# A change to a kernel

A Trainium2 kernel in raw Bass. Each change is traced through the code before it is run; then its result is given, and at the end why.

## The inputs

From the reference program:

~~~python
kernel_name = 'mk_macaron_d1_jaxref_r8_c6a4de'
~~~

The reference program's inputs, by name, type and shape:

~~~text
L0_attn_x: float32 [8, 1024, 128]
L0_attn_Wq: float32 [128, 128]
L0_attn_Wk: float32 [128, 128]
L0_attn_Wv: float32 [128, 128]
L0_attn_Wo: float32 [128, 128]
L0_attn_bo: float32 [128]
L0_ffn_Wg: float32 [8, 128, 512]
L0_ffn_Wu: float32 [8, 128, 512]
L0_ffn_Wd: float32 [8, 512, 128]
~~~

## The kernel

This version passes the check below. Parts that the changes do not touch are left out, as marked.

~~~python
from collections import defaultdict
from contextlib import ExitStack
import concourse.bass as bass
from concourse import mybir
P = 128
F32 = mybir.dt.float32
F16 = mybir.dt.float16
BF16 = mybir.dt.bfloat16
I32 = mybir.dt.int32
ALU = mybir.AluOpType
ACT = mybir.ActivationFunctionType
AX = mybir.AxisListType
LN_EPS = 1e-5
ATT_EPS = 1e-5
HEADS = 16
W_EXP = 4
MIN_EXP = 40
H_EXP = 2 * (7 + W_EXP + 1) - 15
SQUARE_EXP = 20
F_EXP = 14
D_EXP = 8
F_H_EXP = 2 * (F_EXP + 4) - 15
EXP_MASK = 0x7F800000
LAG = 4
ATT_STEP = 102
NORM_LEAD = 15
OWED = {-3: 1, -2: 2, -1: 3, 0: 4, 1: 1, 2: -1, 3: -1, 4: -1, 5: -1}
QUIET = range(-4, 1)
TURNED = 8
SPARE = 680
ROWS_FROM = 20
def macaron_program(nc, x_d, wq_d, wk_d, wv_d, wo_d, bo_d, wg_d, wu_d, wd_d, out_d):
    B, L, E = x_d.shape
    X, _, FF = wg_d.shape
    D = E // HEADS
    T = 512
    TT = T // P
    BB = L // T
    NB = B * BB
    SL = FF // P
    NC = X * SL
    NP = 4
    CUTS = (0, SL, 2 * SL, 4 * SL, NC)
    NZ = len(CUTS) - 1
    assert E == P and BB == 2 and FF % P == 0 and L % T == 0 and X % NP == 0
    MAXIMA = [(1, "root_power", 3), (2, "root_unscale", 3), (2, "root_scale", 3), (3, "group_scales", 1), (3, "w_max", (0, 2)), (2, "w_max", (2, 1)), (7, "w_scale", 4), (8, "w_max", (1, 2)), (9, "w_max", (2, 2)),
              (11, "w_scale", 5), (16, "w_max", (0, 3)),
              (17, "w_max", (0, 4)), (18, "w_max", (1, 3)), (20, "w_max", (1, 4)), (21, "w_max", (2, 3)),
              (22, "w_max", (2, 4)), (22, "w_rows", 6), (25, "w_scale", 6), (40, "h_scales", 0)]
    WARM = (9, 1, 1)
    SPREADS = [(3, 3), (5, 4), (11, 5), (25, 6)]
    LATE = {("g", 1): 3, ("u", 1): 4, ("d", 1): 9, ("g", 2): 12, ("u", 2): 13, ("g", 3): 15, ("u", 3): 16, ("d", 2): 17}
    VECTOR_LOW = {(w, x): SL * x + (16 if x >= 4 else 8) + v for w, v in (("g", -5), ("u", -4), ("d", 1)) for x in range(4 - (w == "d"), X)}
    VECTOR_LOW.update({("g", 2): 13, ("u", 2): 14, ("d", 2): 19, ("g", 1): 4, ("u", 1): 5})
    order = [(1, 0), (1, 1), (1, 2), (1, 3), (2, 0), (1, 4), (2, 1), (1, 5), (2, 2), (1, 6), (1, 7)]
    order += [(2, b) for b in range(3, B)]
    segs = [(f, b * BB + j) for f, b in order for j in range(BB)]
    seg_of = {fb: s for s, fb in enumerate(segs)}
    NS = len(segs)
    NU = NS * NC
    parts = [(s, CUTS[z], CUTS[z + 1]) for z in range(NZ) for s in range(2)] + [(s, 0, NC) for s in range(2, NS - 1)]
    parts += [(NS - 1, 0, ROWS_FROM), (NS - 1, ROWS_FROM, NC)]
    units = [(s, c) for s, c0, c1 in parts for c in range(c0, c1)]
    starts, ends_at, u = [], [], 0
    for s, c0, c1 in parts:
        starts.append(u)
        u += c1 - c0
        ends_at.append(u)
    seg_end = {s: u for (s, _, _), u in zip(parts, ends_at)}
    NE = len(parts)
    R0 = 2 * NZ - 2
    NF, N_ALL = seg_end[0], seg_end[1]
    assert B == 8 and len(seg_of) == 2 * NB
    pe_at, act_at, dve_at, pool_at, sp_at = (defaultdict(list) for _ in range(5))
    load, pair, held = defaultdict(int), {}, {}
    def room(t, n):
        share = {t: min(n, SPARE - load[t])}
        if share[t] < min(n, 192):
            return None
        while sum(share.values()) < n:
            t += 1
            share[t] = min(n - sum(share.values()), SPARE)
            if load[t] + share[t] > SPARE:
                return None
        return share
# ... lines 86 to 98 left out
    def gpsimd(t, kind, i, units):
        while any(t + k in pair for k in range(units)):
            t += 1
        pair.update({t + k: "pool" for k in range(units)})
        pool_at[t].append((kind, i))
        return t + units
    def take(t, kind, i, then=None):
        while t in held or t + 1 in held or (then and room(t + 1, T + 64) is None):
            t += 1
        held[t] = held[t + 1] = (kind, i)
        pe_at[t].append((kind, i))
        if then:
            vector(t + 1, then, i, T + 64)
        return t
    normed = {"": 0, "att_": 0}
    def layer_norm(t, i, of):
        t = vector(t, of + "stats", i, SPARE)
        t = vector(t, of + "aggr", i, SPARE // 2)
        pool_at[t].append((of + "rstd", i))
        t = max(t + 2, normed[of])
        for j in range(TT):
            act_at[t + j].append((of + "norm", TT * i + j))
        act_at[t + TT].append((of + "hi", i))
        t = gpsimd(t + TT + 1, of + "lo", i, 1)
        sp_at[t].append((of + "T", i))
        normed[of] = t
        return t + 1
    evacs = []
    def results(t, e):
        evacs.append((t - 1, "down", e))
        t = vector(t, "turn", e, T + 64)
        sp_at[t].append(("turn_out", e))
        pool_at[t + 3].append(("resid", e))
        return t + 6
    load.update({t: -(T + 64) for t in range(NF)})
    def first_use(x):
        return units.index((0, SL * x))
# ... lines 136 to 153 left out
    def blocks_of(b):
        return range(b * BB, (b + 1) * BB)
# ... lines 156 to 212 left out
        for half in range(2):
# ... lines 214 to 216 left out
        for half in range(2):
# ... lines 218 to 262 left out
    FIRST, LAST = -1, NU + LAG + 8
# ... lines 264 to 269 left out
    down_in, made = defaultdict(list), 0
# ... lines 271 to 282 left out
    with ExitStack() as ctx:
        def sb(name, shape, dt=F32):
            return ctx.enter_context(nc.sbuf_tensor(name, shape, dt))
        wg_hi, wg_lo = sb("wg_hi", [P, NC * P], F16), sb("wg_lo", [P, NC * P], F16)
        wu_hi, wu_lo = sb("wu_hi", [P, NC * P], F16), sb("wu_lo", [P, NC * P], F16)
        wd_hi, wd_lo = sb("wd_hi", [P, NC * P], F16), sb("wd_lo", [P, NC * P], F16)
        x_tok = sb("x_tok", [P, NB * TT, E])
        n_raw = NC * P
        NR = 3
# ... lines 292 to 294 left out
        raw_g, raw_u, raw_d = (arena[:, i * n_raw:(i + 1) * n_raw] for i in range(3))
# ... lines 296 to 303 left out
        def ring(name, i):
            return part[name][:, i % NR * L:(i % NR + 1) * L]
        NHF = 4
        def h_sb(n):
            return arena[:, 3 * n_raw + n % NHF * T:3 * n_raw + (n % NHF + 1) * T]
        silu_sb = sb("silu_sb", [P, 3, T])
        NH = 8
# ... lines 311 to 313 left out
        NX = 2
        xn, xa = sb("xn", [P, NX, 2, T], F16), sb("xa", [P, BB, 2, T], F16)
        xn_hi, xn_lo, xa_hi, xa_lo = xn[:, :, 0, :], xn[:, :, 1, :], xa[:, :, 0, :], xa[:, :, 1, :]
        xn_tok = sb("xn_tok", [P, 2, T])
        half_tok = sb("half_tok", [P, 4, 2, T], F16)
        stats = sb("stats", [P, 4, TT, 6])
# ... lines 320 to 323 left out
        ident, ones = sb("ident", [P, P]), sb("ones", [P, P])
# ... lines 325 to 332 left out
        def col(i):
            return scal[:, i:i + 1]
        def cells(j, k, m=1):
            return scal[:, 16 * j + k:16 * j + k + m]
        amax_row, amax_all, pow2, scale, unscale = ([cells(j, k) for k in range(16)] for j in range(5))
        G, U, DN, Q, K, V, O = (0, 3, 6, 9), (1, 4, 7, 10), (2, 5, 8, 11), 12, 13, 14, 15
        def zone(x):
            return sum(SL * x >= cut for cut in CUTS[1:-1])
# ... lines 341 to 343 left out
        def group(n):
            return sum(units[n][1] >= cut for cut in CUTS[1:-1])
        raw_of = (raw_g, raw_u, raw_d)
        PIECES = [(0, 1), (1, 2), (2, 4), (4, 6), (6, 8)]
        def piece(w, i):
            a, b = PIECES[i]
            return raw_of[w][:, a * FF:b * FF]
        psum = [ctx.enter_context(nc.psum_tensor(f"bank{i}", [P, T], F32)) for i in range(8)]
        NG, NUP = 3, 3
        gate_ps, up_ps, down_ps, misc_ps = psum[0:3], psum[3:6], psum[6], psum[7]
        rep_d = nc.dram_tensor("rep_scratch", (B, 2, P, L), F32, kind="Internal").ap()
        term_d = nc.dram_tensor("term_scratch", (B, D, P, P), F32, kind="Internal").ap()
        turn_d = nc.dram_tensor("turn_scratch", (NE + NB, T, E), F32, kind="Internal").ap()
        rden_d = nc.dram_tensor("rden_scratch", (B, HEADS, L), F32, kind="Internal").ap()
        sems = {}
        def sem(name):
            if name not in sems:
                sems[name] = ctx.enter_context(nc.semaphore(name))
            return sems[name]
        x_rows = x_d.rearrange("b l e -> (b l) e")
        out_rows = out_d.rearrange("b l e -> (b l) e")
        def block_rows(rows, blk):
            return rows[blk * T:(blk + 1) * T, :].rearrange("(t p) e -> p t e", p=P)
        def x_block(blk):
            return x_tok[:, blk * TT:(blk + 1) * TT, :]
        def x_flat(blk):
            return x_block(blk).rearrange("p t e -> p (t e)")
        def cols(j, n=T):
            return slice(j * n, (j + 1) * n)
        def by_vector(w, x):
            return x == 0 or (w, x) in VECTOR_LOW
        def low_of(w, x):
            return sem(f"w{w}_lo" if by_vector(w, x) else f"w{w}_lo_pool")
        def low_count(w, x):
            return sum(by_vector(w, y) == by_vector(w, x) for y in range(x + 1))
        SPREAD = [(0, 1), (1, 1), (2, 1), (3, 2), (5, 1), (6, 3), (9, 3)]
        NROOT = 4
        def scaled_by(w, z):
            return "gud".index(w) + 1 if z == 0 else z + 3 + (w == "d" or z > 1)
        def top_half(j):
            return amax_row[j].bitcast(BF16)[:, 1:2].to_broadcast([P, P])
        def added(r):
            return 16 * (r // D * (D - 1) + r % D)
        block = ctx.enter_context(nc.Block())
        @block.sync
        def _(sp):
            def load_x(blk):
                sp.dma_start(x_block(blk), block_rows(x_rows, blk)).then_inc(sem(f"x_in{blk}"), 16)
            def turn_out(kind, i, to):
                sp.wait_ge(sem("turn"), evac[kind, i])
                for k in range(P // Q32):
                    sp.dma_start(turn_d[to, :, cols(k, Q32)].rearrange("(s p) n -> p s n", p=Q32),
                                 turn_sb[cols(k, Q32), :].rearrange("p (s n) -> p s n", n=Q32)
                                 ).then_inc(sem("turn_out"), 16)
            load_x(0)
            def load_w(w, i):
                pair = slice(*PIECES[i])
                if w < 2:
                    sp.dma_start(piece(w, i).rearrange("p (x f) -> p x f", f=FF),
                                 (wg_d, wu_d)[w][pair, :, :].rearrange("x e f -> e x f")).then_inc(sem(f"w{w}_in{i}"), 16)
                else:
                    sp.dma_start(piece(w, i).rearrange("p (c e) -> p c e", e=E),
                                 wd_d[pair, :, :].rearrange("x (j p) e -> p (x j) e", p=P)).then_inc(sem(f"w{w}_in{i}"), 16)
# ... lines 407 to 491 left out
        def _(pe):
            def take_turn(kind, i):
                before = turn[kind, i] - 1
                if before >= 0:
                    was, k = turns[before]
                    pe.wait_ge(sem(consumer[was]), k + 1)
            def spread(i):
                k, m = SPREAD[i]
                if i < NROOT:
                    pe.wait_ge(sem("w_square"), k + m)
                elif i < NROOT + 2:
                    pe.wait_ge(sem("w_max"), 3 * (i - NROOT) + 1)
                else:
                    pe.wait_ge(sem("w_row"), 1)
                if i >= NROOT:
                    take_turn("spread", i)
                elif i:
                    pe.wait_ge(sem("root_power"), i)
                for j in range(m):
                    if i < NROOT:
                        made = pe.matmul(misc_ps[:, k + j:k + j + 1], ones_half[:, :], amax_row[k + j].bitcast(BF16)[:, 1:2], start=True, stop=True)
                        continue
                    made = pe.matmul(misc_ps[:, cols(j, P)], top_half(k + j), ident_half[:, :], start=True, stop=True)
                made.then_inc(sem("spread"), 1)
            def norm_T(s):
                if s:
                    pe.wait_ge(sem("lo_first"), 1)
                    pe.wait_ge(sem("norm_late"), 6)
                for t in range(TT):
                    if s == 0:
                        pe.wait_ge(sem(("norm", "norm_late")[t // 2]), t % 2 + 1)
                    made = pe.transpose(down_ps[:, cols(t, P)], xn_tok[:, 0, cols(t, P)], ident[:, :])
                made.then_inc(sem("norm_T"), 1)
            def firsts():
                pe.wait_ge(sem("xn_hi"), 1)
                for n in range(NG):
                    if n == 0:
                        pe.wait_ge(sem("wg_first"), 1)
                    elif n == NG - 1:
                        pe.wait_ge(sem("wg_hi"), 1)
                    pe.matmul(gate_ps[n][:, :], wg_hi[:, cols(n, P)], xn_hi[:, 0, :], start=True, stop=False)
                spread(1)
                pe.wait_ge(sem("wg_lo"), 1)
                for n in range(NG):
                    pe.matmul(gate_ps[n][:, :], wg_lo[:, cols(n, P)], xn_hi[:, 0, :], start=False, stop=False)
                spread(2)
                pe.wait_ge(sem("lo_first"), 1)
                for n in range(NG):
                    pe.matmul(gate_ps[n][:, :], wg_hi[:, cols(n, P)], xn_lo[:, 0, :], start=False, stop=True).then_inc(sem("gate"), 1)
                for n in range(NG):
                    if n == 0:
                        pe.wait_ge(sem("wu_first"), 1)
                    elif n == NG - 1:
                        pe.wait_ge(sem("wu_hi"), 1)
                    pe.matmul(up_ps[n][:, :], wu_hi[:, cols(n, P)], xn_hi[:, 0, :], start=True, stop=False)
                    pe.matmul(up_ps[n][:, :], wu_hi[:, cols(n, P)], xn_lo[:, 0, :], start=False, stop=False)
                norm_T(1)
                pe.wait_ge(sem("wu_lo"), 1)
                for n in range(NG):
                    pe.matmul(up_ps[n][:, :], wu_lo[:, cols(n, P)], xn_hi[:, 0, :], start=False, stop=True).then_inc(sem("up"), 1)
            def gate_high(n):
                s, c = units[n]
                i, bank = s % NX, gate_ps[n % NG]
                if c == 0:
                    pe.wait_ge(sem("lo_first"), 2) if s == 1 else pe.wait_ge(sem(f"xn_T{i}"), 16 * (s // NX))
                if s == 0 and c % SL == 0:
                    pe.wait_ge(sem("wg_hi"), c // SL + 1)
                if n >= NG:
                    pe.wait_ge(sem("silu"), n - NG + 1)
                pe.matmul(bank[:, :], wg_hi[:, cols(c, P)], xn_hi[:, i, :], start=True, stop=False)
                pe.matmul(bank[:, :], wg_hi[:, cols(c, P)], xn_lo[:, i, :], start=False, stop=False)
            def gate_low(n):
                s, c = units[n]
                if s == 0 and c % SL == 0:
                    pe.wait_ge(low_of("g", c // SL), low_count("g", c // SL))
                pe.matmul(gate_ps[n % NG][:, :], wg_lo[:, cols(c, P)], xn_hi[:, s % NX, :], start=False, stop=True
                          ).then_inc(sem("gate"), 1)
            def up(n):
                s, c = units[n]
                i, bank = s % NX, up_ps[n % NUP]
                if s == 0 and c % SL == 0:
                    pe.wait_ge(sem("wu_hi"), c // SL + 1)
                if n >= NF + NUP:
                    pe.wait_ge(sem("h_lo"), n - NUP - NF + 1)
                elif n >= NUP:
                    pe.wait_ge(sem("h"), n - NUP + 1)
                pe.matmul(bank[:, :], wu_hi[:, cols(c, P)], xn_hi[:, i, :], start=True, stop=False)
                pe.matmul(bank[:, :], wu_hi[:, cols(c, P)], xn_lo[:, i, :], start=False, stop=False)
                if s == 0 and c % SL == 0:
                    pe.wait_ge(low_of("u", c // SL), low_count("u", c // SL))
                pe.matmul(bank[:, :], wu_lo[:, cols(c, P)], xn_hi[:, i, :], start=False, stop=True).then_inc(sem("up"), 1)
            def down(n):
                s, c = units[n]
                i = n % NH
                pe.wait_ge(sem("h_lo"), n - NF + 1) if n >= NF else pe.wait_ge(sem("h_lo_first"), n + 1)
                if s == 0 and c % SL == 0:
                    pe.wait_ge(sem("wd_hi"), c // SL + 1)
                if n == 0:
                    pe.wait_ge(sem("lo_first"), 2)
                if n and n in starts:
                    k = starts.index(n)
                    pe.wait_ge(sem("down_add"), k) if k <= 2 * NZ else pe.wait_ge(sem("down_evac"), k - 2 * NZ)
                first, last = n in starts, n + 1 in ends_at
                if n >= starts[-1]:
# ... lines 596 to 606 left out
                if s == 0 and c % SL == 0:
                    pe.wait_ge(low_of("d", c // SL), low_count("d", c // SL))
                pe.matmul(down_ps[:, :], wd_lo[:, cols(c, P)], h_hi[:, i, :], start=False, stop=last
                          ).then_inc(sem("down"), 1)
            def down_rows(n, half):
                c, i = units[n][1], n % NH
                first, last = n in starts, n + 1 in ends_at
                for t in (2 * half, 2 * half + 1):
                    out = (misc_ps, down_ps)[half][:, cols(t, P)]
                    pe.matmul(out, h_hi[:, i, cols(t, P)], wd_hi[:, cols(c, P)],
                              start=first and t % 2 == 0, stop=False)
                    pe.matmul(out, h_lo[:, i, cols(t, P)], wd_hi[:, cols(c, P)], start=False, stop=False)
                    made = pe.matmul(out, h_hi[:, i, cols(t, P)], wd_lo[:, cols(c, P)], start=False, stop=last and t % 2 == 1)
                return made
            def project(w, j):
                pe.matmul(misc_ps[:, :], watt_hi[w], xa_hi[:, j, :], start=True, stop=False)
                pe.matmul(misc_ps[:, :], watt_hi[w], xa_lo[:, j, :], start=False, stop=False)
                return pe.matmul(misc_ps[:, :], watt_lo[w], xa_hi[:, j, :], start=False, stop=True)
            def idle(k):
                for _ in range(k):
                    pe.matmul(gate_ps[0][:, 0:P], ones[:, :], ones[:, :], start=True, stop=True)
            pe.wait_ge(sem("pool_half"), 1)
            idle(WARM[0])
            pe.wait_ge(sem("pool_const"), 1)
            spread(0)
            idle(WARM[1])
            norm_T(0)
            idle(WARM[2])
            firsts()
            for n in range(FIRST, LAST):
                if NG <= n < NU:
                    gate_high(n)
                    gate_low(n)
                if NG <= n < NU:
                    up(n)
                for kind, i in pe_at[n]:
                    if kind == "spread":
                        spread(i)
                for i in down_in[n]:
                    down(i)
                for kind, i in pe_at[n]:
                    if kind == "norm_T":
                        norm_T(i)
                    elif kind == "proj_k":
                        pe.wait_ge(sem(f"xa_T{i % BB}"), 16 * (i // BB + 1))
                        pe.wait_ge(sem("watt_turned"), 16)
                        take_turn(kind, i)
                        project(1, i % BB).then_inc(sem("proj_k"), 1)
                    elif kind == "proj_q":
                        take_turn(kind, i)
                        project(0, i % BB).then_inc(sem("proj_q"), 1)
                    elif kind == "proj_v":
                        take_turn(kind, i)
                        project(2, i % BB).then_inc(sem("proj_v"), 1)
                    elif kind == "wo":
                        pe.wait_ge(sem("out_lo"), i // BB + 1)
                        take_turn(kind, i)
                        j = cols(i % BB)
# ... lines 665 to 675 left out
        def _(act):
            def norm(blk, t, k, out, of=0):
                act.activation(xn_tok[:, of, cols(t, P)], x_tok[:, blk * TT + t, :], ACT.Identity,
                               bias=shift[:, k, t:t + 1], scale=rstd[:, k, t:t + 1]).then_inc(sem(out), 1)
            def weight_high(w, hi, raw, of, x):
                z = zone(x)
                act.wait_ge(sem("w_scale"), scaled_by(w, z))
                act.activation(hi[:, cols(x, FF)], raw[:, cols(x, FF)], ACT.Copy, scale=scale[of[z]]
                               ).then_inc(sem(f"w{w}_hi"), 1)
                if not by_vector(w, x):
                    act.activation(raw[:, cols(x, FF)], raw[:, cols(x, FF)], ACT.Copy, scale=scale[of[z]]
                                   ).then_inc(sem(f"w{w}_scaled"), 1)
            def square(j):
                x, w = divmod(j, 3)
                act.wait_ge(sem(f"w{w}_in{x}"), 16)
                if j:
                    act.wait_ge(sem("w_square"), j)
                act.activation(down_sb[:, :], raw_of[w][:, cols(x, FF)], ACT.Square, scale=2.0 ** -SQUARE_EXP,
                               accum_out=amax_row[j]).then_inc(sem("w_square"), 1)
            def silu(n):
                act.wait_ge(sem("gate"), n + 1)
                if n >= 3:
                    act.wait_ge(sem("h"), n - 2)
                act.activation(silu_sb[:, n % 3, :], gate_ps[n % NG][:, :], ACT.Silu, scale=unscale[G[group(n)]]
                               ).then_inc(sem("silu"), 1)
            def high(n):
                act.wait_ge(sem("h"), n + 1)
                if n >= NH:
                    act.wait_ge(sem("down"), n - NH + 1)
                act.activation(h_hi[:, n % NH, :], up_ps[n % NUP][:, :] if n >= NF else h_sb(n), ACT.Copy).then_inc(sem("h_hi"), 1)
            def down_evac(e):
                act.wait_ge(sem("down"), ends_at[e])
                act.wait_ge(sem("turn"), evac["down", e] - 1)
                act.wait_ge(sem("out_scale"), NZ + 1)
                act.activation(down_sb[:, :], down_ps[:, :], ACT.Copy, scale=out_scale[NZ]).then_inc(sem("down_evac"), 1)
            act.wait_ge(sem("pool_half"), 1)
            act.activation(warm[:, :], minus_half[:, :], ACT.Silu)
            square(G[0])
            act.wait_ge(sem("shift"), 1)
            for t in range(2):
                norm(0, t, 0, "norm")
            act.wait_ge(sem("w_scale"), 1)
            j = cols(1, FF // 2)
            act.activation(wg_hi[:, j], raw_g[:, j], ACT.Copy, scale=scale[G[0]]).then_inc(sem("wg_hi"), 1)
            act.wait_ge(sem("norm_T"), 1)
            act.activation(xn_hi[:, 0, :], down_ps[:, :], ACT.Copy).then_inc(sem("xn_hi"), 1)
            square(U[0])
            square(DN[0])
            act.wait_ge(sem("w_scale"), 2)
            for half, made in ((0, "wu_first"), (1, "wu_hi")):
                j = cols(half, FF // 2)
                act.activation(wu_hi[:, j], raw_u[:, j], ACT.Copy, scale=scale[U[0]]).then_inc(sem(made), 1)
            weight_high("d", wd_hi, raw_d, DN, 0)
            silu(0)
            silu(1)
            square(G[1])
            act.wait_ge(sem("norm_T"), 2)
            act.activation(xn_hi[:, 1, :], down_ps[:, :], ACT.Copy).then_inc(sem("xn_hi"), 1)
            square(U[1])
            silu(2)
            for n in range(FIRST, LAST):
                if n - LAG in ends_at[2 * NZ:-1]:
                    down_evac(ends_at.index(n - LAG))
                if 3 <= n < NU:
                    silu(n)
                if 0 <= n - 1 < NU:
                    high(n - 1)
                for kind, i in act_at[n]:
                    if kind == "wg_hi":
                        weight_high("g", wg_hi, raw_g, G, i)
                    elif kind == "wu_hi":
                        weight_high("u", wu_hi, raw_u, U, i)
                    elif kind == "wd_hi":
                        weight_high("d", wd_hi, raw_d, DN, i)
                    elif kind == "norm":
                        k, t = divmod(i, TT)
                        if t == 0:
                            act.wait_ge(sem("shift"), k)
                            act.wait_ge(sem("lo"), k - 2) if k > 2 else act.wait_ge(sem("norm_T"), k)
                        norm(segs[k][1], t, k % 2, "norm")
                    elif kind == "hi":
                        act.wait_ge(sem("norm"), TT * (i - 1) + 2)
                        if i >= 4:
                            act.wait_ge(sem(f"xn_T{i % NX}"), 16 * ((i - 2) // NX))
                        act.activation(half_tok[:, i % 2, 0, :], xn_tok[:, 0, :], ACT.Copy).then_inc(sem("hi"), 1)
                    elif kind == "att_norm":
                        a, t = divmod(i, TT)
# ... lines 763 to 767 left out
                    elif kind == "att_hi":
                        act.wait_ge(sem("att_norm"), TT * (i + 1))
                        if i >= BB:
                            act.wait_ge(sem(f"xa_T{i % BB}"), 16 * (i // BB))
                        act.activation(half_tok[:, 2 + i % 2, 0, :], xn_tok[:, 1, :], ACT.Copy).then_inc(sem("att_hi"), 1)
                    elif kind == "k_evac":
                        b, j = divmod(i, BB)
# ... lines 775 to 779 left out
                        act.activation(ka[:, cols(j)], misc_ps[:, :], ACT.Copy, scale=unscale[K])
                        act.activation(kl[:, cols(j)], misc_ps[:, :], ACT.Relu, scale=unscale[K]).then_inc(sem("k_evac"), 1)
                    elif kind == "q_evac":
                        b, j = divmod(i, BB)
# ... lines 784 to 787 left out
                        act.activation(qa[:, cols(j)], misc_ps[:, :], ACT.Copy, scale=unscale[Q])
                        act.activation(ql[:, cols(j)], misc_ps[:, :], ACT.Relu, scale=unscale[Q]).then_inc(sem("q_evac"), 1)
                    elif kind == "v_evac":
                        b, j = divmod(i, BB)
                        act.wait_ge(sem("proj_v"), i + 1)
                        if b > 1:
                            act.wait_ge(sem("k_v"), BB * D * (b - 1))
                        act.activation(v_T[:, cols(b % 2 * BB + j)], misc_ps[:, :], ACT.Copy).then_inc(sem("v_evac"), 1)
                    elif kind == "out_hi":
                        act.wait_ge(sem("att_out"), BB * (i // BB + 1))
                        j = cols(i % BB)
                        act.activation(out_hi[:, j], num[:, j], ACT.Copy).then_inc(sem("out_hi"), 1)
                    elif kind == "wo_evac":
                        act.wait_ge(sem("wo"), i + 1)
# ... lines 802 to 820 left out
        def _(dve):
            def norm_stats(blk, k, out):
                for t in range(TT):
                    made = dve.bn_stats(stats[:, k, t, :], x_tok[:, blk * TT + t, :])
                made.then_inc(sem(out), 1)
            def norm_aggr(k, done, value, out):
                dve.wait_ge(sem(done), value)
                for t in range(TT):
                    made = dve.bn_aggr(mean_var[:, k, t, :], stats[:, k, t, :])
                made.then_inc(sem(out), 1)
            def piece_max(w, i, to):
                dve.wait_ge(sem(f"w{w}_in{i}"), 16)
                dve.tensor_reduce(to, piece(w, i), AX.X, ALU.max, apply_absolute_value=True).then_inc(sem("w_max"), 1)
            def norm_eps(blk, part, value):
                dve.wait_ge(sem("mean_lead"), value)
                dve.tensor_scalar(var_eps[:, blk, part], mean_var[:, blk, part, 1], LN_EPS, None, ALU.add).then_inc(sem("eps_lead"), 1)
            def norm_shift():
                dve.wait_ge(sem("rstd_lead"), 1)
                dve.scalar_tensor_tensor(shift[:, 0, 0:2], mean_var[:, 0, 0:2, 0], -1.0, rstd[:, 0, 0:2],
                                         ALU.mult, ALU.mult).then_inc(sem("shift"), 1)
            def norm_late(blk, t):
                dve.wait_ge(sem("rstd_lead"), 2 * blk + t // 2 + 1)
                if blk:
                    dve.wait_ge(sem("norm_T"), 1)
                dve.tensor_scalar(xn_tok[:, 0, cols(t, P)], x_tok[:, blk * TT + t, :], mean_var[:, blk, t, 0:1],
                                  rstd[:, blk, t:t + 1], ALU.subtract, ALU.mult).then_inc(sem("norm_late"), 1)
            def lead_stats(blk, t):
                return dve.bn_stats(stats[:, blk, t, :], x_tok[:, blk * TT + t, :])
            def lead_aggr(blk, t):
                return dve.bn_aggr(mean_var[:, blk, t, :], stats[:, blk, t, :])
            def row_maxima(i):
                k, m = SPREAD[i]
                dve.wait_ge(sem("w_max"), 10)
                dve.tensor_reduce(cells(0, k, m), amax_part[:, :, :], AX.X, ALU.max).then_inc(sem("w_row"), 1)
            def root_power(i):
                k, m = SPREAD[i]
                dve.wait_ge(sem("spread"), i + 1)
                for j in range(m):
                    made = dve.tensor_scalar(pow2[k + j].bitcast(I32), misc_ps[:, k + j:k + j + 1].bitcast(I32), 24, 23,
                                             ALU.logical_shift_right, ALU.logical_shift_left)
                made.then_inc(sem("root_power"), 1)
            def root_unscale(i):
                k, m = SPREAD[i]
                dve.wait_ge(sem("root_power"), i + 1)
                for j in range(k, k + m):
                    made = dve.tensor_scalar(unscale[j], pow2[j], 2.0 ** -124, 2.0 ** (64 + SQUARE_EXP - F_EXP), ALU.max, ALU.mult)
                made.then_inc(sem("root_unscale"), 1)
            def root_scale(i):
                k, m = SPREAD[i]
                dve.wait_ge(sem("root_unscale"), i + 1)
                dve.reciprocal(cells(3, k, m), cells(4, k, m)).then_inc(sem("w_scale"), 1)
            def take_scale(k, m, out):
                made = dve.tensor_reduce(cells(1, k, m), misc_ps[:, 0:m * P].rearrange("p (m q) -> p m q", q=P), AX.X, ALU.max)
                made.then_inc(sem("scale_step"), 1)
                chain["scale"] += 1
                dve.wait_ge(sem("scale_step"), chain["scale"])
                for j in range(k, k + m):
                    made = dve.tensor_scalar(pow2[j].bitcast(I32), amax_all[j].bitcast(I32), EXP_MASK, None, ALU.bitwise_and)
                made.then_inc(sem("scale_step"), 1)
                chain["scale"] += 1
                dve.wait_ge(sem("scale_step"), chain["scale"])
                for j in range(k, k + m):
                    made = dve.tensor_scalar(unscale[j], pow2[j], 2.0 ** -MIN_EXP, 2.0 ** -(D_EXP if j == DN[1] else W_EXP), ALU.max, ALU.mult)
                made.then_inc(sem("scale_step"), 1)
                chain["scale"] += 1
                dve.wait_ge(sem("scale_step"), chain["scale"])
                dve.reciprocal(cells(3, k, m), cells(4, k, m)).then_inc(sem(out), 1)
            def weight_scale(i):
                dve.wait_ge(sem("spread"), i + 1)
                take_scale(*SPREAD[i], "w_scale")
            def group_scales(z):
                dve.wait_ge(sem("w_scale"), scaled_by("u", z))
                exp = F_H_EXP if z < 2 else H_EXP
                dve.tensor_scalar(h_first[z], scale[G[z]], 2.0 ** -exp, None, ALU.mult)
                dve.tensor_scalar(gu_unscale[z], unscale[G[z]], unscale[U[z]], 0.5 * 2.0 ** exp, ALU.mult, ALU.mult
                                  ).then_inc(sem("h_first"), 1)
            def group_out(z):
                dve.wait_ge(sem("w_scale"), scaled_by("d", z))
                dve.wait_ge(sem("h_first"), z + 1)
                dve.tensor_scalar(out_scale[z], gu_unscale[z], unscale[DN[z]], None, ALU.mult).then_inc(sem("out_scale"), 1)
            def weight_low(w, hi, lo, raw, of, x):
                dve.wait_ge(sem(f"w{w}_hi"), x + 1)
                dve.scalar_tensor_tensor(lo[:, cols(x, FF)], raw[:, cols(x, FF)], scale[of[zone(x)]], hi[:, cols(x, FF)],
                                         ALU.mult, ALU.subtract).then_inc(low_of(w, x), 1)
            def h(n):
                dve.wait_ge(sem("silu"), n + 1)
                dve.wait_ge(sem("up"), n + 1)
                if n in starts[0:2 * NZ:2]:
                    dve.wait_ge(sem("h_first"), group(n) + 1)
                elif n == N_ALL:
                    dve.wait_ge(sem("h_scales"), 1)
                if NHF <= n < NF:
                    dve.wait_ge(sem("h_lo_first"), n - NHF + 1)
                dve.scalar_tensor_tensor(up_ps[n % NUP][:, :] if n >= NF else h_sb(n), silu_sb[:, n % 3, :],
                                         (h_scale if n >= N_ALL else h_first)[group(n)],
                                         up_ps[n % NUP][:, :],
                                         ALU.mult, ALU.mult).then_inc(sem("h"), 1)
            def low(n):
                dve.wait_ge(sem("h_hi"), n + 1)
                dve.tensor_tensor(h_lo[:, n % NH, :], up_ps[n % NUP][:, :], h_hi[:, n % NH, :], ALU.subtract
                                  ).then_inc(sem("h_lo"), 1)
            def down_add(e):
# ... lines 923 to 926 left out
                if z == 0:
                    dve.wait_ge(sem("wu_hi"), 1)
                    dve.tensor_scalar(total, down_ps[:, :], out_scale[z], None, ALU.mult).then_inc(sem("down_add"), 1)
                    return
                dve.wait_ge(sem("down_add"), e - 1)
# ... lines 932 to 935 left out
                dve.scalar_tensor_tensor(down_sb[:, :] if e >= R0 else total, down_ps[:, :], out_scale[z], total,
                                         ALU.mult, ALU.add).then_inc(sem("down_add"), 1)
            def turn_squares(kind, i):
                if evac[kind, i] > 1:
                    dve.wait_ge(sem("turn_out"), 16 * (P // Q32) * (evac[kind, i] - 1))
                dve.transpose(turn_sb[:, :], down_sb[:, :]).then_inc(sem("turn"), 1)
            chain = {"scale": 0}
            dve.wait_ge(sem("x_in0"), 16)
            lead_stats(0, 0)
            lead_stats(0, 1).then_inc(sem("stats_lead"), 1)
            lead_stats(0, 2)
            dve.wait_ge(sem("stats_lead"), 1)
            lead_aggr(0, 0)
            lead_aggr(0, 1).then_inc(sem("mean_lead"), 1)
            lead_stats(0, 3).then_inc(sem("stats"), 1)
            norm_eps(0, slice(0, 2), 1)
            dve.wait_ge(sem("stats"), 1)
            lead_aggr(0, 2)
            lead_aggr(0, 3).then_inc(sem("mean_lead"), 1)
            norm_eps(0, slice(2, 4), 2)
            norm_shift()
            root_power(0)
            dve.wait_ge(sem("x_in1"), 16)
            lead_stats(1, 0)
            root_unscale(0)
            lead_stats(1, 1).then_inc(sem("stats_lead"), 1)
            root_scale(0)
            norm_late(0, 2)
            norm_late(0, 3)
            dve.wait_ge(sem("stats_lead"), 2)
            lead_aggr(1, 0)
            lead_aggr(1, 1).then_inc(sem("mean_lead"), 1)
            j = cols(0, FF // 2)
            dve.wait_ge(sem("w_scale"), 1)
            dve.tensor_scalar(wg_hi[:, j], raw_g[:, j], scale[G[0]], None, ALU.mult).then_inc(sem("wg_first"), 1)
            norm_eps(1, slice(0, 2), 3)
            dve.wait_ge(sem("wg_first"), 1)
            weight_low("g", wg_hi, wg_lo, raw_g, G, 0)
            dve.wait_ge(sem("xn_hi"), 1)
            dve.tensor_tensor(xn_lo[:, 0, :], down_ps[:, :], xn_hi[:, 0, :], ALU.subtract).then_inc(sem("lo_first"), 1)
            lead_stats(1, 2)
            root_power(1)
            lead_stats(1, 3).then_inc(sem("stats"), 1)
            root_unscale(1)
            lead_aggr(1, 2)
            root_scale(1)
            dve.wait_ge(sem("stats"), 2)
            lead_aggr(1, 3).then_inc(sem("mean_lead"), 1)
            norm_late(1, 0)
            norm_eps(1, slice(2, 4), 4)
            norm_late(1, 1)
            root_power(2)
            group_scales(0)
            root_unscale(2)
            root_scale(2)
            group_out(0)
            norm_late(1, 2)
            norm_late(1, 3)
            weight_low("u", wu_hi, wu_lo, raw_u, U, 0)
            weight_low("d", wd_hi, wd_lo, raw_d, DN, 0)
            h(0)
            dve.wait_ge(sem("xn_hi"), 2)
            dve.tensor_tensor(xn_lo[:, 1, :], down_ps[:, :], xn_hi[:, 1, :], ALU.subtract).then_inc(sem("lo_first"), 1)
            h(1)
            for n in range(FIRST, LAST):
                if 2 <= n < NU:
                    h(n)
                if n - LAG + 1 in ends_at[:2 * NZ]:
                    down_add(ends_at.index(n - LAG + 1))
                if NF <= n - 1 < NU:
                    low(n - 1)
                for kind, i in dve_at[n]:
                    if kind == "w_max":
                        w, j = i
                        piece_max(w, j, amax_row[3 * j + w] if j < 3 else amax_part[:, w, j - 3:j - 2])
                    elif kind == "wg_lo":
                        weight_low("g", wg_hi, wg_lo, raw_g, G, i)
                    elif kind == "wu_lo":
                        weight_low("u", wu_hi, wu_lo, raw_u, U, i)
                    elif kind == "wd_lo":
                        weight_low("d", wd_hi, wd_lo, raw_d, DN, i)
                    elif kind == "root_power":
                        root_power(i)
                    elif kind == "root_unscale":
                        root_unscale(i)
                    elif kind == "root_scale":
                        root_scale(i)
                    elif kind == "group_scales":
                        group_scales(i)
# ... lines 1025 to 1049 left out
                    elif kind == "turn":
                        dve.wait_ge(sem("down_add"), i + 1) if i < 2 * NZ else dve.wait_ge(sem("down_evac"), i - 2 * NZ + 1)
                        turn_squares("down", i)
                    elif kind == "wo_turn":
                        dve.wait_ge(sem("wo_evac"), i + 1)
                        turn_squares("wo", i)
                    elif kind == "resid":
                        dve.wait_ge(sem("resid"), 16 * (NE - 1 - R0))
                        for half in range(2):
                            j = cols(half, T // 2)
                            x = x_flat(segs[-1][1])[:, j]
                            dve.wait_ge(sem("down_rows"), half + 1)
                            dve.scalar_tensor_tensor(x, (misc_ps, down_ps)[half][:, j], out_scale[NZ], x, ALU.mult, ALU.add
                                                     ).then_inc(sem("resid_last"), 1)
# ... lines 1064 to 1102 left out
                    elif kind == "recip":
                        b, half = divmod(i, 2)
                        dve.wait_ge(sem("den_eps"), b + 1)
                        dve.reciprocal(den_all[:, cols(half, P // 2)], den_all[:, cols(half, P // 2)]).then_inc(sem("recip"), 1)
                    elif kind == "watt_max":
                        for j in (2 * i, 2 * i + 1):
# ... lines 1109 to 1111 left out
                    elif kind == "watt_scale":
                        dve.wait_ge(sem("watt_spread"), 1)
                        take_scale(Q, 4, "watt_scale")
                        dve.wait_ge(sem("watt_scale"), 1)
                        dve.tensor_tensor(out_unscale, unscale[V], unscale[O], ALU.mult).then_inc(sem("out_unscale"), 1)
                    elif kind == "watt_lo":
                        dve.wait_ge(sem("watt_hi"), i + 1)
                        dve.scalar_tensor_tensor(watt_half[:, 4 + i, :], watt_raw[i][:, :], scale[Q + i], watt_half[:, i, :],
                                                 ALU.mult, ALU.subtract).then_inc(sem("watt_lo"), 1)
        @block.gpsimd
        def _(pool):
            def row_scale(k, of, i):
                pool.wait_ge(sem(of + "mean_var"), i + 1 if of else i - 1)
                pool.tensor_scalar(var_eps[:, k, :], mean_var[:, k, :, 1], LN_EPS, None, ALU.add).then_inc(sem("pool_step"), 1)
                pool.tensor_scalar(shift[:, k, :], mean_var[:, k, :, 0], -1.0, None, ALU.mult)
                chain["step"] += 1
                pool.wait_ge(sem("pool_step"), chain["step"])
                pool.tensor_tensor(rstd[:, k, :], var_eps[:, k, :], minus_half[:, :], ALU.pow).then_inc(sem("pool_step"), 1)
                chain["step"] += 1
                pool.wait_ge(sem("pool_step"), chain["step"])
                pool.tensor_tensor(shift[:, k, :], shift[:, k, :], rstd[:, k, :], ALU.mult).then_inc(sem(of + "shift"), 1)
            chain = {"step": 0}
            def weight_low(w, hi, lo, raw, x):
                pool.wait_ge(sem(f"w{w}_scaled"), low_count(w, x))
                pool.tensor_tensor(lo[:, cols(x, FF)], raw[:, cols(x, FF)], hi[:, cols(x, FF)], ALU.subtract
                                   ).then_inc(low_of(w, x), 1)
            def low(n):
                pool.wait_ge(sem("h_hi"), n + 1)
                if n >= NH:
                    pool.wait_ge(sem("down"), n - NH + 1)
                pool.tensor_tensor(h_lo[:, n % NH, :], h_sb(n), h_hi[:, n % NH, :], ALU.subtract).then_inc(sem("h_lo_first"), 1)
            pool.memset(ident[:, :], 0.0).then_inc(sem("pool_zero"), 1)
            pool.memset(ident_half[:, :], 0.0).then_inc(sem("pool_zero"), 1)
            pool.memset(ones[:, :], 1.0)
# ... lines 1146 to 1235 left out
_INS = ['L0_attn_x', 'L0_attn_Wq', 'L0_attn_Wk', 'L0_attn_Wv', 'L0_attn_Wo', 'L0_attn_bo',
        'L0_ffn_Wg', 'L0_ffn_Wu', 'L0_ffn_Wd']
def kernel(**inputs):
# ... lines 1239 to 1244 left out
    for name in _INS:
        a = _np.ascontiguousarray(inputs[name])
        arrays[f"in_{name}"] = a
        args.append(nc.dram_tensor(f"in_{name}", a.shape, _mybir.dt.from_np(a.dtype), kind="ExternalInput").ap())
    shape = inputs['L0_attn_x'].shape
    out = nc.dram_tensor("out_0", shape, _mybir.dt.float32, kind="ExternalOutput").ap()
# ... lines 1251 to 1254 left out
~~~

## The check

Each version is built for the chip and then run in the instruction-level simulator with its race detector on. The run must end, and the outputs must be finite and agree with the reference within bounds. A version can fail by a data race, a semaphore race, a deadlock, NaN or inf, wrong values, a read of memory that it has not written, or a refusal by the build. The simulator fills memory that was never written with NaN and refuses most reads of bytes that still belong to an earlier tile. The race detector takes semaphore waits and drains, with what follows from them, as order. Queue order serves between TensorE's matmuls and transposes, except in the row-tile case below; on another engine it does not order a compute instruction's write after an earlier compute instruction's read, whatever the distance. It also counts as data races, when nothing orders them, two engines on one PSUM bank and 32-partition quadrant, reads included; two matmuls from different row tiles of one tiling mode into one bank and quadrant; and two Pool instructions in which different Q7 cores both read or both write the same 16 partitions, the cores being counted from each operand's start partition. A wait on an engine's compute instruction covers its earlier compute instructions. Most reads of SBUF or PSUM bytes last written under another tensor's name are refused, padding included.

## Change 1, to the kernel above

~~~diff
--- before.py
+++ after.py
@@ -43,12 +43,12 @@
     CUTS = (0, SL, 2 * SL, 4 * SL, NC)
     NZ = len(CUTS) - 1
     assert E == P and BB == 2 and FF % P == 0 and L % T == 0 and X % NP == 0
-    MAXIMA = [(1, "root_power", 3), (2, "root_unscale", 3), (2, "root_scale", 3), (3, "group_scales", 1), (3, "w_max", (0, 2)), (2, "w_max", (2, 1)), (7, "w_scale", 4), (8, "w_max", (1, 2)), (9, "w_max", (2, 2)),
+    MAXIMA = [(2, "root_power", 3), (2, "root_unscale", 3), (2, "root_scale", 3), (3, "group_scales", 1), (3, "w_max", (0, 2)), (2, "w_max", (2, 1)), (7, "w_scale", 4), (8, "w_max", (1, 2)), (9, "w_max", (2, 2)),
               (11, "w_scale", 5), (16, "w_max", (0, 3)),
               (17, "w_max", (0, 4)), (18, "w_max", (1, 3)), (20, "w_max", (1, 4)), (21, "w_max", (2, 3)),
               (22, "w_max", (2, 4)), (22, "w_rows", 6), (25, "w_scale", 6), (40, "h_scales", 0)]
     WARM = (9, 1, 1)
-    SPREADS = [(3, 3), (5, 4), (11, 5), (25, 6)]
+    SPREADS = [(5, 4), (11, 5), (25, 6)]
     LATE = {("g", 1): 3, ("u", 1): 4, ("d", 1): 9, ("g", 2): 12, ("u", 2): 13, ("g", 3): 15, ("u", 3): 16, ("d", 2): 17}
     VECTOR_LOW = {(w, x): SL * x + (16 if x >= 4 else 8) + v for w, v in (("g", -5), ("u", -4), ("d", 1)) for x in range(4 - (w == "d"), X)}
     VECTOR_LOW.update({("g", 2): 13, ("u", 2): 14, ("d", 2): 19, ("g", 1): 4, ("u", 1): 5})
@@ -520,9 +520,13 @@
                 for t in range(TT):
                     if s == 0:
                         pe.wait_ge(sem(("norm", "norm_late")[t // 2]), t % 2 + 1)
-                    made = pe.transpose(down_ps[:, cols(t, P)], xn_tok[:, 0, cols(t, P)], ident[:, :])
+                    to = up_ps[NUP - 1] if s == 0 and t >= 2 else down_ps
+                    made = pe.transpose(to[:, cols(t, P)], xn_tok[:, 0, cols(t, P)], ident[:, :])
+                    if s == 0 and t == 1:
+                        made.then_inc(sem("norm_T_first"), 1)
                 made.then_inc(sem("norm_T"), 1)
             def firsts():
+                pe.wait_ge(sem("xn_first"), 1)
                 pe.wait_ge(sem("xn_hi"), 1)
                 for n in range(NG):
                     if n == 0:
@@ -545,10 +549,10 @@
                         pe.wait_ge(sem("wu_hi"), 1)
                     pe.matmul(up_ps[n][:, :], wu_hi[:, cols(n, P)], xn_hi[:, 0, :], start=True, stop=False)
                     pe.matmul(up_ps[n][:, :], wu_hi[:, cols(n, P)], xn_lo[:, 0, :], start=False, stop=False)
-                norm_T(1)
                 pe.wait_ge(sem("wu_lo"), 1)
                 for n in range(NG):
                     pe.matmul(up_ps[n][:, :], wu_lo[:, cols(n, P)], xn_hi[:, 0, :], start=False, stop=True).then_inc(sem("up"), 1)
+                norm_T(1)
             def gate_high(n):
                 s, c = units[n]
                 i, bank = s % NX, gate_ps[n % NG]
@@ -637,6 +641,8 @@
                 if NG <= n < NU:
                     gate_high(n)
                     gate_low(n)
+                if n == SL:
+                    spread(3)
                 if NG <= n < NU:
                     up(n)
                 for kind, i in pe_at[n]:
@@ -717,8 +723,9 @@
             act.wait_ge(sem("w_scale"), 1)
             j = cols(1, FF // 2)
             act.activation(wg_hi[:, j], raw_g[:, j], ACT.Copy, scale=scale[G[0]]).then_inc(sem("wg_hi"), 1)
-            act.wait_ge(sem("norm_T"), 1)
-            act.activation(xn_hi[:, 0, :], down_ps[:, :], ACT.Copy).then_inc(sem("xn_hi"), 1)
+            act.wait_ge(sem("norm_T_first"), 1)
+            j = cols(0, T // 2)
+            act.activation(xn_hi[:, 0, j], down_ps[:, j], ACT.Copy).then_inc(sem("xn_first"), 1)
             square(U[0])
             square(DN[0])
             act.wait_ge(sem("w_scale"), 2)
@@ -728,9 +735,9 @@
             weight_high("d", wd_hi, raw_d, DN, 0)
             silu(0)
             silu(1)
-            square(G[1])
             act.wait_ge(sem("norm_T"), 2)
             act.activation(xn_hi[:, 1, :], down_ps[:, :], ACT.Copy).then_inc(sem("xn_hi"), 1)
+            square(G[1])
             square(U[1])
             silu(2)
             for n in range(FIRST, LAST):
@@ -958,45 +965,52 @@
             dve.wait_ge(sem("x_in1"), 16)
             lead_stats(1, 0)
             root_unscale(0)
+            norm_late(0, 2)
+            root_scale(0)
+            norm_late(0, 3)
+            j = cols(0, FF // 2)
+            dve.wait_ge(sem("w_scale"), 1)
+            dve.tensor_scalar(wg_hi[:, j], raw_g[:, j], scale[G[0]], None, ALU.mult).then_inc(sem("wg_first"), 1)
             lead_stats(1, 1).then_inc(sem("stats_lead"), 1)
-            root_scale(0)
-            norm_late(0, 2)
-            norm_late(0, 3)
+            j = cols(1, T // 2)
+            dve.wait_ge(sem("norm_T"), 1)
+            dve.tensor_scalar(xn_hi[:, 0, j], up_ps[NUP - 1][:, j], 1.0, None, ALU.mult).then_inc(sem("xn_hi"), 1)
+            dve.wait_ge(sem("wg_first"), 1)
+            weight_low("g", wg_hi, wg_lo, raw_g, G, 0)
+            dve.wait_ge(sem("xn_first"), 1)
+            dve.wait_ge(sem("xn_hi"), 1)
+            for half, bank in enumerate((down_ps, up_ps[NUP - 1])):
+                j = cols(half, T // 2)
+                made = dve.tensor_tensor(xn_lo[:, 0, j], bank[:, j], xn_hi[:, 0, j], ALU.subtract)
+            made.then_inc(sem("lo_first"), 1)
+            root_power(1)
             dve.wait_ge(sem("stats_lead"), 2)
             lead_aggr(1, 0)
             lead_aggr(1, 1).then_inc(sem("mean_lead"), 1)
-            j = cols(0, FF // 2)
-            dve.wait_ge(sem("w_scale"), 1)
-            dve.tensor_scalar(wg_hi[:, j], raw_g[:, j], scale[G[0]], None, ALU.mult).then_inc(sem("wg_first"), 1)
+            root_unscale(1)
+            lead_stats(1, 2)
+            root_scale(1)
             norm_eps(1, slice(0, 2), 3)
-            dve.wait_ge(sem("wg_first"), 1)
-            weight_low("g", wg_hi, wg_lo, raw_g, G, 0)
-            dve.wait_ge(sem("xn_hi"), 1)
-            dve.tensor_tensor(xn_lo[:, 0, :], down_ps[:, :], xn_hi[:, 0, :], ALU.subtract).then_inc(sem("lo_first"), 1)
-            lead_stats(1, 2)
-            root_power(1)
             lead_stats(1, 3).then_inc(sem("stats"), 1)
-            root_unscale(1)
             lead_aggr(1, 2)
-            root_scale(1)
+            root_power(2)
             dve.wait_ge(sem("stats"), 2)
             lead_aggr(1, 3).then_inc(sem("mean_lead"), 1)
+            root_unscale(2)
+            norm_eps(1, slice(2, 4), 4)
+            root_scale(2)
+            group_scales(0)
+            weight_low("u", wu_hi, wu_lo, raw_u, U, 0)
             norm_late(1, 0)
-            norm_eps(1, slice(2, 4), 4)
+            group_out(0)
             norm_late(1, 1)
-            root_power(2)
-            group_scales(0)
-            root_unscale(2)
-            root_scale(2)
-            group_out(0)
             norm_late(1, 2)
             norm_late(1, 3)
-            weight_low("u", wu_hi, wu_lo, raw_u, U, 0)
-            weight_low("d", wd_hi, wd_lo, raw_d, DN, 0)
             h(0)
             dve.wait_ge(sem("xn_hi"), 2)
             dve.tensor_tensor(xn_lo[:, 1, :], down_ps[:, :], xn_hi[:, 1, :], ALU.subtract).then_inc(sem("lo_first"), 1)
             h(1)
+            weight_low("d", wd_hi, wd_lo, raw_d, DN, 0)
             for n in range(FIRST, LAST):
                 if 2 <= n < NU:
                     h(n)
~~~

### Trace

1. The hunks in order.
 - Schedule: `"root_power", 3` moves from slot 1 to slot 2, and `(3, 3)` leaves SPREADS.
 - PE `norm_T`: for s == 0, t = 2 and 3 go to `up_ps[NUP - 1]` (bank 5, columns 256:512). New semaphore `norm_T_first` is raised at t = 1.
 - PE `firsts`: it waits on the new `xn_first` as well, and `norm_T(1)` moves behind the `wu_lo` matmuls.
 - PE loop: `spread(3)` is issued at n == SL, before `up(n)`.
 - ACT: only columns 0:256 of `xn_hi[:, 0]` are converted, raising `xn_first`. `square(G[1])` moves behind the second `xn_hi`.
 - DVE: the prologue is reordered. DVE writes columns 256:512 of `xn_hi[:, 0]`, and `xn_lo[:, 0]` is made in two halves. `weight_low("d", ...)` moves behind `h(1)`.

2. Sizes. PIECES ends at 8, so X = 8. `VECTOR_LOW` uses SL * x + 16 for x >= 4. Unit x = 4 is first used at 4 * 2 * SL = 8 * SL, so SL = 4. `firsts` covers n = 0..2, and `spread(3)` runs at n = 4.

3. Are the split transposes ordered against their readers? t = 0 and 1 write bank 6 and raise `norm_T_first` to 1, which ACT awaits before reading `down_ps[:, 0:256]`. PE is then writing bank 5, a different bank. DVE reads bank 5 after `norm_T` >= 1, raised by t = 3. The `xn_lo` pair waits for `xn_first` >= 1 and `xn_hi` >= 1, so both source halves are written and ACT has finished with bank 6. The increment on the second `tensor_tensor` covers the first. PE reuses bank 5 in `up_ps[2]` and bank 6 in `norm_T(1)` only after `lo_first` >= 1. Closed.

4. Can `xn_hi` be met by the wrong increment? DVE raises it to 1 and ACT to 2. ACT's increment needs `norm_T` >= 2, hence PE past `lo_first` >= 1, hence DVE past its own wait for `xn_hi` >= 1. The order is fixed by these waits, so this is no semaphore race.

5. Does the prologue deadlock?
 - `spread(1)` needs `w_square` 2, from `square(U[0])` right after `xn_first`, and `root_power` 1.
 - `spread(2)` needs `w_square` 3 and `root_power` 2. DVE's `root_power(1)` needs only `spread` 2.
 - ACT awaits `w_scale` 2 from `root_scale(1)`; nothing before that on DVE needs `wu_hi`.
 - `root_power(2)` needs `spread` 3, whose `wg_lo` is already done.
 - `weight_low("u", ...)` needs `wu_hi` 1, which ACT gives after `w_scale` 2.
 - `norm_T(1)` needs `norm_late` 6: two for block 0 and four for block 1, all before `h(0)`. `h(0)` needs `up` 1, now issued ahead of `norm_T(1)`.
 No cycle.

6. Does moving `spread(3)` stall the loop? It needs `w_square` 5 and `root_power` 3, both from the prologues. At PE n = 4, `gate_high(4)` needs `silu` 2. DVE at slot 2 runs `h(2)` and then `root_power(3)`, which needs `spread` 4. ACT at slot 3 may wait for `w_scale` 4, but PE up to `spread(3)` needs no later `silu`. The order resolves.

7. Does `spread(4)` lose its guard once `spread(3)` leaves the turns? `spread(4)` overwrites columns 0:128 of `misc_ps`, and `root_power(3)` reads columns 3:5. It still waits for `w_max` >= 1. The first `w_max` is listed at slot 2, behind `root_power` 3 in MAXIMA; a wait on it covers earlier DVE work. The body of `vector` is partly left out, so exact slots are not claimed; the printed list gives no fault here.

8. Reordered statistics, block 1. `lead_stats(1, 0)` and `lead_stats(1, 1)` are covered by `dve.wait_ge(sem("stats_lead"), 2)` before their aggregates. `norm_eps(1, slice(0, 2), 3)` waits for `mean_lead` 3. `lead_aggr(1, 3)` is behind `stats` >= 2.

9. What orders `lead_aggr(1, 2)` after `lead_stats(1, 2)`? The first writes `mean_var[:, 1, 2, :]` from `stats[:, 1, 2, :]`, which the second writes. Before the change the sequence was `lead_stats(1, 2)`, `root_power(1)`, `lead_stats(1, 3)`, `root_unscale(1)`, `lead_aggr(1, 2)`. There `root_unscale(1)` waits for `root_power` >= 2, raised by an instruction behind `lead_stats(1, 2)`, so that wait covered the statistics.

10. After the change the sequence is `root_power(1)`, the two aggregates, `root_unscale(1)`, `lead_stats(1, 2)`, `root_scale(1)`, `norm_eps(1, slice(0, 2), 3)`, `lead_stats(1, 3)`, `lead_aggr(1, 2)`. The waits between writer and reader are two:
 - `root_scale(1)` waits for `root_unscale` >= 2, raised before `lead_stats(1, 2)`.
 - `norm_eps` waits for `mean_lead` >= 3, raised by `lead_aggr(1, 1)`, also before it.
 Neither covers the write. `dve.wait_ge(sem("stats"), 2)` comes only after `lead_aggr(1, 2)`, behind `root_power(2)`. The wait inside `root_power(2)` is also too late.

11. Can queue order serve? The Trainium skill's Vector engine page says that the per-op drain does not make a same-engine read after write safe, though it measured that one intervening DVE op removed the stale read. Here three instructions intervene, so the silicon would probably read good values. The check, however, takes waits and drains as order and grants queue order to TensorE. The write and read of `stats[:, 1, 2, :]` have neither wait nor drain between them. That leaves an unordered read after write.

12. Remaining moves. `weight_low("g", ...)` keeps its waits on `wg_first` and `wg_hi`. `group_scales(0)` waits for `w_scale` 2, and `group_out(0)` for `w_scale` 3 and `h_first` 1. `norm_late(1, t)` waits for `rstd_lead` 3 or 4 and `norm_T` 1. `weight_low("d", ...)` still waits for `wd_hi` 1. The new `tensor_scalar` reads fp32 PSUM and writes fp16 SBUF, which is legal, and each `tensor_tensor` has one PSUM input.

13. Weighing. The PSUM split, the semaphores and the deadlock paths close. The one finding is `lead_aggr(1, 2)`, which lost the covering wait that the old position of `root_power(1)` gave. It stands in the code on every schedule, early in the run. The doubt is whether the detector accepts three intervening DVE instructions as order for a read after a write. The forecast is a data race on `stats`.

Verdict before the run: it fails with a data race (chance of passing: 27 in 100).

### Result

The version failed with a data race.

~~~text
RaceCondition: Single-core race (core 0)
READ(stats) without proper synchronization with prior op WRITE(stats) which is DVE instruction #28, but this READ is only synchronized with DVE instructions through #27.
Prior Instruction I-20997 : DVE BNStats out=[dt.float32@stats_set+36:[[96, 128], [1, 6]]] in=[dt.float32@x_tok_set+768:[[8192, 128], [1, 128]]] 
Current Instruction I-21003 : DVE BNStatsAggregate out=[dt.float32@mean_var_set+12:[[32, 128], [1, 2]]] in=[dt.float32@stats_set+36:[[96, 128], [1, 6]]] 
~~~

## Trying a fix

Steps 9 and 10 found this fault. The read, DVE I-21003, is `lead_aggr(1, 2)`; the write, #28 or I-20997, is `lead_stats(1, 2)`, with order only through #27. The aggregate must follow the existing `stats` >= 2 wait, whose increment comes behind that write.

~~~diff
--- before.py
+++ after.py
@@ -993,7 +993,7 @@
             norm_eps(1, slice(0, 2), 3)
             lead_stats(1, 3).then_inc(sem("stats"), 1)
-            lead_aggr(1, 2)
             root_power(2)
             dve.wait_ge(sem("stats"), 2)
+            lead_aggr(1, 2)
             lead_aggr(1, 3).then_inc(sem("mean_lead"), 1)
             root_unscale(2)
~~~

The second `stats` increment is on `lead_stats(1, 3)`, behind `lead_stats(1, 2)`, so the wait covers both writes before either aggregate. `mean_lead` 4 still follows both aggregates, so `norm_eps(1, slice(2, 4), 4)` stays covered. `root_power(2)` already preceded the last aggregate, so no new wait cycle arises. The remaining risk is a second fault that the early stop hid, chiefly in left-out turn or slot code around `spread(3)`. Chance of passing: 85 in 100.

The patched version passed the check.

The pass confirms that waiting for `stats` >= 2 before `lead_aggr(1, 2)` closes the race and adds no deadlock; the patched version was not run on a chip. It cures the fault, giving up that aggregate's place ahead of `root_power(2)`. "The aggregate must follow the existing `stats` >= 2 wait" is too strong: `lead_stats(1, 2)` in front of `lead_aggr(1, 1)` would let the `mean_lead` 3 wait cover it.

## Why change 1 failed

The deciding rule is the check's: waits and drains order one DVE instruction after another, and queue order does not. Before the change, the `root_power` wait in `root_unscale(1)` protected the read, because `root_power(1)` stood behind the write.

On a chip harm is unlikely, since the Vector engine page measured that one intervening DVE op removes the stale read, though for other instructions.

The trace in hindsight. Steps 9 and 10 decided it, and both hold. The count of three intervening instructions in step 11 holds: a reciprocal, a `tensor_scalar` and a `bn_stats`. Its claim that the write and the read have neither wait nor drain between them is too strong: the two waits that step 10 lists stand between them, but neither covers the write. Step 13's doubt is settled for the check: intervening DVE instructions give no order. Step 7 rested partly on left-out slot placement, and step 6 on an assumed slot for an ACT wait; the patched version keeps both moves and passed, so neither hid a fault that the check finds.

To carry over. When DVE instructions are reordered, list for each write and later read or write of the same bytes on that engine, and for each read and later write, which wait or drain covered the pair, including waits of unrelated interleaved helpers. Then check that the awaited increment is still on the earlier instruction or behind it, and that the wait is still ahead of the later one.
